# A change to a kernel

A Trainium2 kernel in Tile for eight cores. Each change is traced through the code before it is run; then its result is given, and at the end why.

## The reference

~~~python
import numpy as np
import jax
import jax.numpy as jnp
def _softmax(x, axis=-1):
    return jax.nn.softmax(x, axis=axis)
def _gelu(x):
    return jax.nn.gelu(x, approximate=True)
def _silu(x):
    return jax.nn.silu(x)
def _sigmoid(x):
    return jax.nn.sigmoid(x)
def _layernorm(x, axis=-1, eps=1e-05):
    m = jnp.mean(x, axis=axis, keepdims=True)
    v = jnp.var(x, axis=axis, keepdims=True)
    return (x - m) / jnp.sqrt(v + eps)
def _scatter_add(tgt, idx, src, axis=0):
    return tgt.at[idx].add(src)
def _segment_sum(src, seg, n):
    return jax.ops.segment_sum(src, seg, n)
kernel_name = 'mk_rec_standalone_d1_rec_r8_a2f685'
def setup_float32(seed: int=0):
    np.random.seed(seed)
    _w = jnp.asarray
    def _rec_inputs():
        import jax
        import jax.numpy as jnp
        _rk = jax.random.key(0)
        r_entity_idxs = jax.random.bernoulli(jax.random.fold_in(_rk, 1), 0.5, (1024, 12500)).astype(jnp.float32)
        return r_entity_idxs
    r_entity_idxs = _rec_inputs()
    def _L0_rec_setup():
        import jax, jax.numpy as jnp
        import numpy as np
        BATCH = 256
        N_ENTITIES = 12500
        LATENT = 128
        key = jax.random.key(0)
        k1, k2 = jax.random.split(key)
        entity_idxs = jax.random.randint(k1, (BATCH, N_ENTITIES), 0, 2).astype(jnp.float32)
        W = jax.random.normal(k2, (LATENT, N_ENTITIES), dtype=jnp.float32) * (1.0 / np.sqrt(N_ENTITIES))
        return {'entity_idxs': entity_idxs, 'W': W}
    _L0_rec_all = _L0_rec_setup()
    _L0_rec_in = {k: v for k, v in _L0_rec_all.items() if k in ('W',)}
    del _L0_rec_all
    return {'r_entity_idxs': r_entity_idxs, 'L0_rec_W': _L0_rec_in['W']}
def reference_float32(r_entity_idxs, L0_rec_W):
    import jax
    import jax.numpy as jnp
    def _L0_rec_ref(entity_idxs, W):
        import jax, jax.numpy as jnp
        import numpy as np
        BATCH = 256
        N_ENTITIES = 12500
        LATENT = 128
        entities = jnp.einsum('be,le->bl', entity_idxs, W)
        s = jnp.sum(entity_idxs, axis=1)
        s_safe = jnp.where(s != 0, s, 1.0)
        scale = jnp.where(s != 0, 1.0 / s_safe, 1.0)
        return entities * scale[:, None]
    y = _L0_rec_ref(r_entity_idxs, L0_rec_W)
    return y
_drawn_inputs = setup_float32
def setup_float32(seed=0):
    import zlib
    import numpy as np
    out = dict(_drawn_inputs(seed))
    spreads = {}
    factors = {}
    for name, (base, spread) in spreads.items():
        noise = np.random.default_rng([zlib.crc32(name.encode()), seed]).standard_normal(out[name].shape)
        drawn = base * np.exp(spread * noise) if base else spread * noise
        out[name] = jnp.asarray(drawn.astype(out[name].dtype))
    for name, factor in factors.items():
        out[name] = (out[name] * factor).astype(out[name].dtype)
    return out
def setup_inputs():
    return {k: jnp.asarray(v).astype(jnp.bfloat16) for k, v in setup_float32(0).items()}
def reference(**inputs):
    out = reference_float32(**{k: v.astype(jnp.float32) for k, v in inputs.items()})
    return jax.tree.map(lambda v: v.astype(jnp.bfloat16), out)
~~~

## The kernel

This version passes the check below.

~~~python
import concourse.bass as bass
from concourse import mybir
from concourse.libnrt import PhysicalAddress
from concourse.libnrt import ArmIdentity
from concourse.masks import make_identity
from concourse.replica_groups import get_dma_mask_from_physical
BF = mybir.dt.bfloat16
F32 = mybir.dt.float32
U32 = mybir.dt.uint32
ALU = mybir.AluOpType
ACTF = mybir.ActivationFunctionType
P = 128
E = 12500
CE = 1536
G = CE // 4
NB = 8
CB = G // 64
REM0 = 8 * CE
REM = E - REM0
GROUPS = [list(range(8))]
PE_, ACT_, POOL_, SP_, DVE_ = (
    mybir.EngineType.PE,
    mybir.EngineType.Activation,
    mybir.EngineType.Pool,
    mybir.EngineType.SP,
    mybir.EngineType.DVE,
)
def input_shard_spec():
    return {}
def kernel(tc, ins, outs):
    nc = tc.nc
    x, w, out = ins["r_entity_idxs"], ins["L0_rec_W"], outs[0]
    phys_of = {a.logical: a.pa for a in (ArmIdentity(k, n=128) for k in range(128))}
    with tc.tile_pool(name="sb", bufs=1) as sb, tc.tile_pool(
        name="ps", bufs=1, space=bass.MemoryType.PSUM
    ) as ps:
        ident = sb.tile([P, P], BF, name="ident")
        wst = sb.tile([P, 4, G], BF, name="wst")
        wtr = sb.tile([P, CB, P], U32, name="wtr")
        wt1 = sb.tile([P, CB, 2, 129], BF, name="wt1")
        xst = [sb.tile([P, 4, G], BF, name=f"xst{k}") for k in range(NB)]
        xtr = [sb.tile([P, CB, P], U32, name=f"xtr{k}") for k in range(NB)]
        xl = sb.tile([P, REM], BF, name="xl")
        wl = sb.tile([P, REM], BF, name="wl")
        xlt = sb.tile([P, 2, P], BF, name="xlt")
        wlt = sb.tile([P, 2, 129], BF, name="wlt")
        part = [sb.tile([P, 130], BF, name=f"part{k}") for k in range(NB + 1)]
        recv = [sb.tile([P, 8, 130], BF, name=f"recv{k}") for k in range(NB + 1)]
        y = [sb.tile([P, P], BF, name=f"y{k}") for k in range(NB)]
        small = sb.tile([P, NB, 4], F32, name="small")
        for t in recv:
            nc.gpsimd.memset(t[:], 0.0)
        make_identity(nc, ident[:])
        nc.gpsimd.memset(wt1[:, :, :, 128:129], 1.0)
        nc.gpsimd.memset(wlt[:, :, 128:129], 1.0)
        for arm in tc.SwitchCoreId([SP_, ACT_], n=128):
            r = arm.logical % 8
            c0 = r * CE
            engs = [nc.sync, nc.scalar]
            n = 0
            def load(dst, src):
                nonlocal n
                engs[n % 2].dma_start(out=dst, in_=src)
                n += 1
            for g in range(4):
                load(
                    wst[32 * g : 32 * g + 32, :, :],
                    w[:, c0 + g * G : c0 + (g + 1) * G].rearrange(
                        "(h i) e -> i h e", i=32
                    ),
                )
            for k in range(NB):
                for g in range(4):
                    load(
                        xst[k][32 * g : 32 * g + 32, :, :],
                        x[
                            k * P : (k + 1) * P, c0 + g * G : c0 + (g + 1) * G
                        ].rearrange("(h i) e -> i h e", i=32),
                    )
                if k == 0:
                    load(xl[:], x[r * P : (r + 1) * P, REM0:E])
                    load(wl[:], w[:, REM0:E])
        def blocks_out(t):
            return t[:].rearrange("p c (h i) -> p h c i", i=32)
        nc.vector.transpose(out=blocks_out(wtr), in_=wst[:].bitcast(U32))
        nc.scalar.copy(
            out=wt1[:, :, :, 0:128].rearrange("p c t l -> p c l t"),
            in_=wtr[:].bitcast(BF).rearrange("p c (l t) -> p c l t", t=2),
        )
        accs = [ps.tile([P, 512], F32, name=f"acc{k}", tag="acc", bufs=4) for k in range(NB)]
        def evac(k, acc):
            nc.scalar.copy(out=part[k][:, 0:128], in_=acc[:, 0:128])
            nc.scalar.copy(out=part[k][:].bitcast(F32)[:, 64:65], in_=acc[:, 128:129])
        with tc.collective(
            replica_groups=GROUPS, shared_outs=[t[:] for t in recv], sems=NB + 1
        ) as cc:
            def send(k):
                for arm in tc.SwitchCoreId([POOL_], n=128):
                    r = arm.logical % 8
                    root = phys_of[arm.logical - r]
                    if r:
                        cc.remote_dma(
                            recv[k][:, r, :],
                            part[k][:],
                            remote_sem=cc.sems[k],
                            dma_engine_mask=get_dma_mask_from_physical(
                                arm.pa.phys, root.phys
                            ),
                            pid=root.pnc,
                            routing_id=root.rid,
                        )
                    else:
                        if k == 0:
                            cc.wait_entry_barrier(synchronizes=[])
                        if k == NB:
                            nc.gpsimd.tensor_copy(recv[k][:, 0, :], part[k][:])
                        total = sum(
                            get_dma_mask_from_physical(
                                phys_of[arm.logical + s].phys, root.phys
                            ).bit_count()
                            for s in range(1, 8)
                        )
                        cc.wait_inc(cc.sems[k], total, acquire=[recv[k][:]])
            def stage(k):
                nc.vector.transpose(out=blocks_out(xtr[k]), in_=xst[k][:].bitcast(U32))
                xb = xtr[k][:].bitcast(BF).rearrange("p c (b t) -> p c t b", t=2)
                for c in range(CB):
                    for t in range(2):
                        nc.tensor.matmul(
                            accs[k][:, 0:129],
                            lhsT=xb[:, c, t, :],
                            rhs=wt1[:, c, t, :],
                            start=(c == 0 and t == 0),
                            stop=(c == CB - 1 and t == 1),
                        )
                evac(k, accs[k])
                send(k)
            def left():
                tp = ps.tile([P, 4, P], BF, name="tp")
                sizes = [128, REM - 128]
                for q, sz in enumerate(sizes):
                    nc.tensor.transpose(
                        tp[0:sz, q, :], xl[:, q * P : q * P + sz], ident[:]
                    )
                    nc.tensor.transpose(
                        tp[0:sz, 2 + q, :], wl[:, q * P : q * P + sz], ident[:]
                    )
                for q, sz in enumerate(sizes):
                    nc.scalar.copy(out=xlt[0:sz, q, :], in_=tp[0:sz, q, :])
                    nc.scalar.copy(out=wlt[0:sz, q, 0:128], in_=tp[0:sz, 2 + q, :])
                al = ps.tile([P, 512], F32, name="accl")
                for q, sz in enumerate(sizes):
                    nc.tensor.matmul(
                        al[:, 0:129],
                        lhsT=xlt[0:sz, q, :],
                        rhs=wlt[0:sz, q, :],
                        start=q == 0,
                        stop=q == 1,
                    )
                evac(NB, al)
                send(NB)
            def finish(k):
                acc = accs[k]
                srcs = [recv[k][:, r, 0:128] for r in range(1, 8)] + [recv[NB][:, k, 0:128]]
                for j, s in enumerate(srcs):
                    nc.tensor.matmul(
                        acc[:, 0:128],
                        lhsT=ident[:],
                        rhs=s,
                        start=False,
                        stop=j == 7,
                        skip_group_check=True,
                    )
                sm = small[:, k, :]
                nc.vector.reduce_sum(
                    out=sm[:, 0:1],
                    in_=recv[k][:].bitcast(F32)[:, 1:8, 64:65].rearrange("p r o -> p (r o)"),
                    axis=mybir.AxisListType.X,
                )
                nc.vector.scalar_tensor_tensor(
                    out=sm[:, 1:2],
                    in0=sm[:, 0:1],
                    scalar=recv[NB][:].bitcast(F32)[:, k, 64:65],
                    in1=part[k][:].bitcast(F32)[:, 64:65],
                    op0=ALU.add,
                    op1=ALU.add,
                )
                nc.vector.scalar_tensor_tensor(
                    out=sm[:, 2:3],
                    in0=sm[:, 1:2],
                    scalar=0.0,
                    in1=sm[:, 1:2],
                    op0=ALU.is_equal,
                    op1=ALU.add,
                )
                nc.vector.reciprocal(out=sm[:, 3:4], in_=sm[:, 2:3])
                nc.vector.tensor_scalar(
                    out=y[k][:],
                    in0=acc[:, 0:128],
                    scalar1=sm[:, 3:4],
                    scalar2=None,
                    op0=ALU.mult,
                )
                nc.sync.dma_start(out=out[k * P : (k + 1) * P, :], in_=y[k][:])
            stage(0)
            left()
            for k in range(1, NB):
                stage(k)
                if k >= 2:
                    finish(k - 2)
            finish(NB - 2)
            finish(NB - 1)
~~~

## The check

Each version is built for the chip and then run in the instruction-level simulator with its race detector on. The run must end, and the outputs must be finite and agree with the reference within bounds. A version can fail by a data race, a semaphore race, a deadlock, NaN or inf, wrong values, a read of memory that it has not written, or a refusal by the build. The simulator fills memory that was never written with NaN and refuses most reads of bytes that still belong to an earlier tile. Tile gives a tile its slot at its first write; tiles of one tag take their slots in the order in which the code first writes them, while other ready work may be reordered; a deadlock over slots is found when the kernel is built. The race detector takes semaphore waits and drains, with what follows from them, as order. Queue order serves between TensorE's matmuls and transposes, except in the row-tile case below; on another engine it does not order a compute instruction's write after an earlier compute instruction's read, whatever the distance. It also counts as data races, when nothing orders them, two engines on one PSUM bank and 32-partition quadrant, reads included; two matmuls from different row tiles of one tiling mode into one bank and quadrant; and two Pool instructions in which different Q7 cores both read or both write the same 16 partitions, the cores being counted from each operand's start partition. A wait on an engine's compute instruction covers its earlier compute instructions. Most reads of SBUF or PSUM bytes last written under another tensor's name are refused, padding included.

## Change 1, to the kernel above

~~~diff
--- before.py
+++ after.py
@@ -17,6 +17,7 @@
 CB = G // 64
 REM0 = 8 * CE
 REM = E - REM0
+LOADS = [(0, 2), (2, 2), (4, 2), (6, 1), (7, 1)]
 GROUPS = [list(range(8))]
 PE_, ACT_, POOL_, SP_, DVE_ = (
     mybir.EngineType.PE,
@@ -38,7 +39,12 @@
         wst = sb.tile([P, 4, G], BF, name="wst")
         wtr = sb.tile([P, CB, P], U32, name="wtr")
         wt1 = sb.tile([P, CB, 2, 129], BF, name="wt1")
-        xst = [sb.tile([P, 4, G], BF, name=f"xst{k}") for k in range(NB)]
+        xst = [sb.tile([P, 4 * nb, G], BF, name=f"xst{b0}") for b0, nb in LOADS]
+        xsrc = {
+            b0 + j: t[:, 4 * j : 4 * j + 4, :]
+            for t, (b0, nb) in zip(xst, LOADS)
+            for j in range(nb)
+        }
         xtr = [sb.tile([P, CB, P], U32, name=f"xtr{k}") for k in range(NB)]
         xl = sb.tile([P, REM], BF, name="xl")
         wl = sb.tile([P, REM], BF, name="wl")
@@ -48,38 +54,29 @@
         recv = [sb.tile([P, 8, 130], BF, name=f"recv{k}") for k in range(NB + 1)]
         y = [sb.tile([P, P], BF, name=f"y{k}") for k in range(NB)]
         small = sb.tile([P, NB, 4], F32, name="small")
-        for t in recv:
-            nc.gpsimd.memset(t[:], 0.0)
+        for k, t in enumerate(recv):
+            eng = nc.vector if k % 2 else nc.gpsimd
+            eng.memset(t[:].bitcast(F32), 0.0)
         make_identity(nc, ident[:])
         nc.gpsimd.memset(wt1[:, :, :, 128:129], 1.0)
         nc.gpsimd.memset(wlt[:, :, 128:129], 1.0)
-        for arm in tc.SwitchCoreId([SP_, ACT_], n=128):
+        for arm in tc.SwitchCoreId([SP_], n=128):
             r = arm.logical % 8
             c0 = r * CE
-            engs = [nc.sync, nc.scalar]
-            n = 0
-            def load(dst, src):
-                nonlocal n
-                engs[n % 2].dma_start(out=dst, in_=src)
-                n += 1
-            for g in range(4):
-                load(
-                    wst[32 * g : 32 * g + 32, :, :],
-                    w[:, c0 + g * G : c0 + (g + 1) * G].rearrange(
-                        "(h i) e -> i h e", i=32
-                    ),
-                )
-            for k in range(NB):
+            def load(dst, src, rows):
                 for g in range(4):
-                    load(
-                        xst[k][32 * g : 32 * g + 32, :, :],
-                        x[
-                            k * P : (k + 1) * P, c0 + g * G : c0 + (g + 1) * G
-                        ].rearrange("(h i) e -> i h e", i=32),
-                    )
-                if k == 0:
-                    load(xl[:], x[r * P : (r + 1) * P, REM0:E])
-                    load(wl[:], w[:, REM0:E])
+                    nc.sync.dma_start(
+                        out=dst[32 * g : 32 * g + 32, :, :],
+                        in_=src[rows, c0 + g * G : c0 + (g + 1) * G].rearrange(
+                            "(h i) e -> i h e", i=32
+                        ),
+                    )
+            load(wst[:], w, slice(0, P))
+            for j, (b0, nb) in enumerate(LOADS):
+                load(xst[j][:], x, slice(b0 * P, (b0 + nb) * P))
+                if j == 0:
+                    nc.sync.dma_start(out=xl[:], in_=x[r * P : (r + 1) * P, REM0:E])
+                    nc.sync.dma_start(out=wl[:], in_=w[:, REM0:E])
         def blocks_out(t):
             return t[:].rearrange("p c (h i) -> p h c i", i=32)
         nc.vector.transpose(out=blocks_out(wtr), in_=wst[:].bitcast(U32))
@@ -122,7 +119,7 @@
                         )
                         cc.wait_inc(cc.sems[k], total, acquire=[recv[k][:]])
             def stage(k):
-                nc.vector.transpose(out=blocks_out(xtr[k]), in_=xst[k][:].bitcast(U32))
+                nc.vector.transpose(out=blocks_out(xtr[k]), in_=xsrc[k].bitcast(U32))
                 xb = xtr[k][:].bitcast(BF).rearrange("p c (b t) -> p c t b", t=2)
                 for c in range(CB):
                     for t in range(2):
~~~

### Trace

1. The diff, in order.
 - `LOADS` is new: five (first block, block count) pairs.
 - The eight `xst` tiles become five, of shape [128, 4·nb, 384] bf16, and `xsrc` maps each block to a slice.
 - The `recv` memsets go through an fp32 view, with odd k on the Vector engine and even k on Pool.
 - The load switch covers `SP_` alone; `load` takes a `rows` slice and issues four DMAs on `nc.sync`. Activation issues no input load.
 - `stage(k)` transposes from `xsrc[k]`.
 - PSUM tags, `cc.sems`, sends, matmuls and `finish` are untouched.

2. Does `LOADS` cover blocks 0 to 7 once each? (0,2) gives 0,1; (2,2) gives 2,3; (4,2) gives 4,5; then 6 and 7. The `xsrc` comprehension binds `t` together with its pair by `zip`, so keys 0..7 each appear once. Names are xst0, xst2, xst4, xst6 and xst7, all distinct. Bytes per partition: 3·(8·384·2) + 2·(4·384·2) = 18432 + 6144 = 24576, equal to 8·3072. Space does not grow.

3. Do the DMA shapes agree? First trip, `load(wst[:], w, slice(0, P))`, g=0: destination is [32, 4, 384]; source is `w[0:128, c0:c0+384]`, split by "(h i) e -> i h e" with i=32 into [32, 4, 384]. For j=0, rows 0:256 give h=8, and the destination `dst[0:32, :, :]` is [32, 8, 384]. For j=2, rows 512:768 give h=8 again. For j=4, rows 896:1024 give h=4 into [32, 4, 384]. For r=7, g=3 the columns end at 7·1536+1536 = 12288, which is `REM0`, inside 12500. Every shape matches and nothing leaves its tensor.

4. Does a slice of a merged tile hold the right batch rows? Element h of the merged tile at partition 32g+i holds x row b0·128 + 32h + i. `t[:, 4 * j : 4 * j + 4, :]` with j=1 takes h=4..7, hence rows (b0+1)·128 + 32(h−4) + i. For block 3 (b0=2, j=1) these are rows 384..511, the same as `k * P` for k=3. The column groups by g are unaltered, so `wtr` and `xtr` still pair the same columns.

5. Is the bitcast of a slice legal? The slice starts 4·384 = 1536 bf16 elements, 3072 bytes, into the row. That is a multiple of 4, and the last dimension is 384, contiguous and even. The view is [128, 4, 192] uint32; the output `blocks_out(xtr[k])` is [128, 4, 6, 32], with 6·32 = 192. Partition stepping stays in dim 0, as the Trainium skill's SBUF page requires, and the three later levels remain inside one row.

6. Are the transposes ordered after every load? Each tile receives four DMAs for partitions 0–31, 32–63, 64–95 and 96–127. `stage(1)` reads xst0 at h=4..7, written by the same four DMAs that serve block 0. Tile records the accesses to that tile and places waits for them. The Trainium skill's DMA page says one queue gives no completion order, but no order is borrowed from the queue here: the tile's own completion waits carry it. No xst tile is rewritten, so no write-after-read arises.

7. Does restricting the switch to `SP_` leave an instruction outside its engine? Inside the arm only `nc.sync.dma_start` occurs, including those for `xl` and `wl`. `c0` is read by `load` during the same arm's trip, so the closure has the right value. Each arm issues 4 + 20 + 2 = 26 DMAs, a constant count across arms. The loads read inputs and write first-use tiles; none waits on compute. The output DMAs, also on SP, come later, so no cycle forms. A load has at most 32·8 runs of 768 bytes, far under the 65,535 descriptors per engine.

8. Are the memsets legal and complete? `t[:].bitcast(F32)` turns [128, 8, 130] into [128, 8, 65], 2080 bytes per partition either way. An fp32 zero is two bf16 zeros. Vector and Pool both may write SBUF. Trips: k=0 Pool, k=1 Vector, k=7 Vector, k=8 Pool. The tile name is still `recv{k}`, so no foreign-name read appears. `recv[8][:, 0, :]`, later written by the Pool `tensor_copy`, was zeroed on Pool over all partitions with the same 16-partition split per core.

9. Can a peer's remote write land before the root's Vector memset? Earlier all memsets were on Pool, which also issues the collective's instructions; now four are on another engine. The root must not tell its peers it is ready until recv1, recv3, recv5 and recv7 are zeroed. The buffers are named in `shared_outs=[t[:] for t in recv]`, opened after the memsets, and the Tile dependency tracking goes by tile accesses, across engines. The entry signal must therefore depend on each declared buffer's last writer. `cc.wait_entry_barrier(synchronizes=[])` is the root's own wait and orders nothing about its memsets. The internals of the entry signal are not printed; the declared list is the line on which the order rests.

10. Do the consumers still see the writes? `cc.wait_inc(..., acquire=[recv[k][:]])` counts seven senders' increments as before, and `finish` reads `recv[k][:, 1:8]` after it. The sender side, `part[k]`, is written by `evac` as before. The Vector memset is an earlier Vector instruction than `reduce_sum` on the same bytes, with the collective's waits between.

11. Do the neighbours on the engines cause trouble? Vector gains four memsets without inputs, so the hang rule for two SBUF inputs in different quadrants does not take them as its first party. Pool loses four memsets; `make_identity` and the ones columns touch other tiles. Activation loses load issue, and its copies do not depend on it. Nothing touches PSUM.

12. Weighing: indexing, sizes and load waits close by arithmetic. The riskiest new access is the Vector memset of odd `recv` tiles against remote writes from other cores, closed by `shared_outs=[t[:] for t in recv]`. No certain fault appears on any schedule; the forecast is that the version passes, with a data race on recv as the remaining doubt.

Verdict before the run: it passes the check (chance of passing: 87 in 100).

### Result

The version passed the check.

## Why change 1 passed

A near version read memory that it had not written, or went out of bounds:

~~~text
concourse.bass_interp.WorkerFailure: Worker process crashed during simulation: 8 (exit code 1)
Worker 8 raised RuntimeError: Attempt to read data for sbuf tensor recv0_130 (id: 36) accessed memory that's uninitialized
~~~

From that version to this one:

~~~diff
--- before.py
+++ after.py
@@ -55,4 +55,7 @@
         y = [sb.tile([P, P], BF, name=f"y{k}") for k in range(NB)]
         small = sb.tile([P, NB, 4], F32, name="small")
+        for k, t in enumerate(recv):
+            eng = nc.vector if k % 2 else nc.gpsimd
+            eng.memset(t[:].bitcast(F32), 0.0)
         make_identity(nc, ident[:])
         nc.gpsimd.memset(wt1[:, :, :, 128:129], 1.0)
~~~

`finish(k)` is not inside a `SwitchCoreId` arm, so all eight cores run it. It reads `recv[k][:, r, 0:128]` for r = 1..7, the count column through `[:, 1:8, 64:65]`, and `recv[NB][:, k, 0:128]`. The code sends remote writes only to `root = phys_of[arm.logical - r]`. On the seven other cores nothing arrives in any `recv` tile. Their only writer is the memset loop, which this change rewrites.

The near version omits that loop and stops on `recv0_130`, "accessed memory that's uninitialized". Slots 1..7 of `recv[0]` are filled on the root and named in `acquire=[recv[k][:]]`. The failing core is therefore likely a non-root one in `finish(0)`; the message names neither the instruction nor the role of worker 8.

The deciding rule comes from the check's text: a version can fail by a read of memory that it has not written, and here `finish` reads `recv` on every core. The new loop satisfies it. `enumerate(recv)` visits all nine tiles, and `t[:].bitcast(F32)` spans 8·65 words, 2080 bytes per partition, the whole [8, 130] bf16 row. Engine choice by parity skips no tile. The kernel before the change was protected by `nc.gpsimd.memset(t[:], 0.0)`. On the root, `shared_outs=[t[:] for t in recv]` declares the zeroed tiles to the collective, and no race with peers' writes was reported.

On a chip. No chip run of this version is shown, and a pass in the simulator leaves that open.

The trace in hindsight. The forecast was right. Step 8 decided it: all nine tiles are written, in full, under their own names. It treats this as legality and coverage, though, and never says who needs the zeros. Step 10 follows the root's receives and the senders' `part[k]`; that the seven cores that receive nothing also run `finish` and read their own `recv` tiles is missing, and the near version's message likely points there. Step 9 rested on left-out lines, the collective's entry signal, and said so. The pass settles its doubt for this simulator run: the detector reported no race between the Vector memsets and remote writes.

To carry over. When a change rewrites the initialisation of receive buffers in a gather to one root, check that every tile is still fully written on the cores that receive nothing but run the same consuming code.
